# A change to a kernel

A Trainium2 kernel in raw Bass. Each change is traced through the code before it is run; then its result is given, and at the end why.

## The inputs

From the reference program:

~~~python
kernel_name = 'mk_flamingo_gated_d4_seqx_r8_32d3bf'
~~~

The reference program's inputs, by name, type and shape:

~~~text
x: float32 [8, 128, 512]
ctx_4096: float32 [8, 128, 512]
mask_BxSxS2_bk0: bool [8, 128, 128]
mask_1x1xSxS2_ff0: float32 [1, 1, 128, 128]
g_xattn: float32 [4]
g_ffn: float32 [4]
L0_xattn_Wq: float32 [512, 512]
L0_xattn_Wk: float32 [512, 128]
L0_xattn_Wv: float32 [512, 128]
L0_xattn_Wo: float32 [512, 512]
L0_ffn_A: float32 [8, 16, 512]
L0_ffn_B: float32 [8, 512, 16]
L0_ffn_Wr: float32 [8, 512]
L0_ffn_br: float32 [8]
L1_xattn_position_bias: float32 [32, 128, 128]
L1_xattn_ln_weight: float32 [512]
L1_xattn_w_q: float32 [4096, 512]
L1_xattn_w_k: float32 [4096, 512]
L1_xattn_w_v: float32 [4096, 512]
L1_xattn_w_out: float32 [512, 4096]
L1_ffn_W_base: float32 [512, 512]
L1_ffn_gate_W: float32 [8, 512]
L1_ffn_A: float32 [8, 8, 512]
L1_ffn_B: float32 [8, 512, 8]
L2_xattn_q_proj_w: float32 [4096, 512]
L2_xattn_k_proj_w: float32 [1024, 512]
L2_xattn_v_proj_w: float32 [1024, 512]
L2_xattn_o_proj_w: float32 [512, 4096]
L2_xattn_q_norm_w: float32 [128]
L2_xattn_k_norm_w: float32 [128]
L2_ffn_gate_w: float32 [1376, 512]
L2_ffn_up_w: float32 [1376, 512]
L2_ffn_down_w: float32 [512, 1376]
L2_ffn_gate_a: float32 [16, 512]
L2_ffn_gate_b: float32 [1376, 16]
L2_ffn_up_a: float32 [16, 512]
L2_ffn_up_b: float32 [1376, 16]
L2_ffn_down_a: float32 [16, 1376]
L2_ffn_down_b: float32 [512, 16]
L3_xattn_Wq: float32 [512, 4096]
L3_xattn_Wk: float32 [512, 512]
L3_xattn_Wv: float32 [512, 512]
L3_xattn_Wo: float32 [4096, 512]
L3_ffn_qweight: int32 [512, 384]
L3_ffn_weight_scale: float32 [512, 1]
L3_ffn_weight_zero_point: float32 [512, 1]
L3_ffn_bias: float32 [512]
~~~

## The kernel

This version passes the check below. Parts that the changes do not touch are left out, as marked.

~~~python
from contextlib import ExitStack
import numpy as np
import concourse.bass as bass
from concourse import mybir
F32 = mybir.dt.float32
F32R = mybir.dt.float32r
I32 = mybir.dt.int32
U8 = mybir.dt.uint8
U32 = mybir.dt.uint32
ALU = mybir.AluOpType
ACT = mybir.ActivationFunctionType
AX_X = mybir.AxisListType.X
P = 128
B = 8
D = 512
# ... lines 16 to 20 left out
RAW = 2
SPLIT_FIRST = 10
RING = 8
# ... lines 24 to 202 left out
def build(nc, x_in, ctx_t, mask, mask_add, gates, stream, lora_bias, position_bias, ln_weight,
          qk_norm, qweight, q_scale, q_zero, q_bias, out):
    ctx = ExitStack()
    with ctx:
# ... lines 207 to 226 left out
        w_hi = sb("w_hi", [P, RING, D], F32R)
        w_lo = sb("w_lo", [P, RING, D], F32R)
        raw = sb("raw", [P, RAW, D])
# ... lines 230 to 232 left out
        zero = sb("zero", [P, 1])
# ... lines 234 to 249 left out
        with ExitStack() as st:
            A0 = {
                "qT": sb("qT0", [P, 4, TOK], F32, st),
                "kz": sb("kz", [P, 4, B, 2 * P], F32, st),
                "kT": sb("kT0", [P, TOK], F32, st),
                "vT": sb("vT0", [P, TOK], F32, st),
                "va": sb("va", [P, B, 8, 17], F32, st),
# ... lines 257 to 264 left out
            with ExitStack() as first:
                A0["ctx_raw"] = sb("ctx_raw", [P, KT, TOK], F32, first)
            A0["pr"] = sb("shifted", [P, 3, 2 * D], F32, st)
            A0["pT"] = sb("pT0", [P, 2, D], F32, st)
# ... lines 269 to 281 left out
            A2["vc"] = sb("vc2", [P, B, P], F32, st)
            A2["sq"] = sb("sq2", [P, D], F32, st)
            A2["madd"] = sb("madd", [P, P], F32, st)
            A2["rq"] = sb("rq", [P, 4, 4], F32, st)
            A2["rk"] = sb("rk", [P, 2, 8], F32, st)
            A2["qk_w"] = sb("qk_w", [P, 2], F32, st)
        with ExitStack() as st:
            A3 = attention_buffers(st, 3)
            A3["kT"] = sb("kT3", [P, 4, B, 2 * P], F32, st)
            A3["v"] = sb("v3", [P, 2, B, D], F32, st)
            A3["vc"] = sb("vc3", [P, 2, B, P], F32, st)
            M3["sc"] = sb("q_sc", [P, KT], F32, st)
            M3["zp"] = sb("q_zp", [P, KT], F32, st)
        BUF = [A0, A1, A2, A3]
        def mixture_buffers(n):
            with ExitStack() as st:
                return {
                    "lgT": sb(f"lgT{n}", [P, TOK], F32, st), "lowT": sb(f"lowT{n}", [P, TOK], F32, st),
                    "pr": sb(f"pr{n}", [P, B, 8], F32, st), "pw": sb(f"pw{n}", [P, B, 8], F32, st),
                    "s1": sb(f"s1{n}", [P, B, 8], F32, st), "s2": sb(f"s2{n}", [P, B, 8], F32, st),
                    "ex": sb(f"ex{n}", [P, 8], F32, st), "red": sb(f"red{n}", [P, 2, B], F32, st),
                    "sx": sb(f"sx{n}", [P, B, P], F32, st), "hm": sb(f"hm{n}", [P, TOK], F32, st),
                    "h_hi": sb(f"h_hi{n}", [P, TOK], F32R, st), "h_lo": sb(f"h_lo{n}", [P, TOK], F32R, st),
                }
        LOGITS = {0: slice(0, 8), 1: slice(64, 72)}
        MIX = {0: mixture_buffers(0), 1: mixture_buffers(1)}
        with ExitStack() as st:
            M2 = {
                "low": sb("low", [P, TOK], F32R, st),
                "sg": sb("sg", [P, 2, HALF], F32, st), "hid": sb("hid", [P, 2, HALF], F32, st),
                "h_hi": sb("hid_hi", [P, 2, TOK], F32R, st), "h_lo": sb("hid_lo", [P, 2, TOK], F32R, st),
                "dl": sb("dl", [P, TOK], F32R, st),
            }
        def bank(name):
            return ctx.enter_context(nc.psum_tensor(name, [P, D], F32))
        four = ctx.enter_context(nc.psum_tensor("four", [P, 4, D], F32))
        J = [four[:, 0, :], four[:, 1, :]]
        S = [four[:, 2, :], four[:, 3, :]]
        T = bank("turned")
        V = bank("value")
        O = [bank("outp0"), bank("outp1")]
        TV = [T, V]
        KEY_BANKS = [S[1], J[1], J[0], S[0]]
        def piece_bank(layer, what):
            no = layer.piece[what]
            return KEY_BANKS[no % 4][:, :] if what[0] == "K" else J[no % 2][:, :]
        raw_in = [sem(f"raw_in{k}") for k in range(RAW)]
        w_hi_done = sem("w_hi_done")
        w_done = sem("w_done")
        w_free = sem("w_free")
        x_in_s = [sem("x_in0"), sem("x_in1")]
        gate_in, pb_in = sem("gate_in"), sem("pb_in")
        ctx_in = [sem(f"ctx_in{kt}") for kt in range(KT)]
        phase_in = {n: sem(f"phase_in{n}") for n in ("F0", "L1", "L2", "F3")}
        kz_in = [sem("kz_in_first"), sem("kz_in_rest")]
        setup_done = sem("setup_done")
        gate_done = sem("gate_done")
        ctx_hi_done, ctx_done = sem("ctx_hi_done"), sem("ctx_done")
        stored = sem("stored")
        ln_rows = sem("ln_rows")
        ln_turned = sem("ln_turned")
        ln_hi, ln_lo = sem("ln_hi"), sem("ln_lo")
        ln_tiny = sem("ln_tiny")
        ln_y = sem("ln_y")
        def sems(suffix, names):
            return {name: sem(name + suffix) for name in names.split()}
        common = "scores turned values proj outp j_out exp pT a_hi top inv g_inv a_lo x_acc"
        AS = [
            sems("_L0", "proj j_out vt v_rows wk cleared scores tiny sub exp turned pT values normed a_turned "
                        "a_hi a_lo outp x_acc"),
            sems("_L1", common + " seen masked clamp sum m_ready r2 added"),
            sems("_L2", common + " seen vc qss sq ksum newton rms k_turned k_out wqk"),
            sems("_L3", common + " vc"),
        ]
        FS = [
            sems("_F0", "proj low l_turned probs s_exp sx s_turned hm h_hi h_lo outp x_acc tiny"),
            sems("_F1", "proj low l_turned probs s_exp sx s_turned hm h_hi h_lo outp x_acc tiny"),
            sems("_F2", "proj low_hi low_lo silu hid h_hi h_lo lora dl dl_hi dl_lo outp x_acc"),
            sems("_F3", "codes wn w_turned wT_hi wT_lo outp biased x_acc"),
# ... lines 361 to 366 stand in the diff
        LN2 = 2
        ADDS = []
        for n in range(4):
            ADDS.append((AS[n]["x_acc"], len(ATT[n].tile)))
            ADDS.append((FS[n]["x_acc"], {0: B, 1: 2 * B, 2: HIDDEN_TILES * B, 3: B}[n]))
        def phase_start(eng, n):
            if n:
                eng.wait_ge(*ADDS[n - 1])
        def f32(ap):
            return ap.bitcast(F32)
        def tokens(b):
            return slice(b * P, (b + 1) * P)
        def half(t):
            return slice(t * HALF, (t + 1) * HALF)
        def newton_base(layer, what):
            return (RSQRT + 1) * B + RSQRT * (layer.rstd[what] - 1 - 2 * B)
        def chunk_no(layer, what):
            return CHUNK_AT[(layer.name, what)]
        @block.sync
        def _(sp):
            for k in range(RAW):
                sp.dma_start(raw[:, k, :], stream[k]).then_inc(raw_in[k], 16)
            def load(c, chunk_free):
                sp.wait_ge(w_done, chunk_free)
# ... lines 391 to 397 stand in the diff
                    for odd in range(2):
                        row, kv = 32 * a + 16 * odd, 2 * r + a // 2
                        sp.dma_start(A0["kz"][row:row + 16, r, :, odd * P:(odd + 1) * P],
                                     A0["kT"][16 * kv:16 * kv + 16, :].rearrange("p (b t) -> p b t", b=B))\
                            .then_inc(kz_in[min(r, 1)], 16)
            with sp.Fori(0, (STREAM_LEN - SPLIT_FIRST) // RAW) as it:
                for k in range(RAW):
                    sp.wait_ge(w_done, it * RAW + (SPLIT_FIRST - RAW + k + 1))
                    sp.dma_start(raw[:, k, :], stream[it * RAW + (SPLIT_FIRST + k)]).then_inc(raw_in[k], 16)
            for b in range(B):
                sp.wait_ge(FS[3]["x_acc"], b + 1)
                sp.dma_start(out[b], x[:, b, :]).then_inc(stored, 16)
            sp.wait_ge(stored, 16 * B)
        @block.gpsimd
        def _(pool):
            pool.memset(ident[:, :], 0.0).then_inc(setup_done, 1)
            pool.memset(ones[:, :], 1.0).then_inc(setup_done, 1)
            pool.memset(zero[:, :], 0.0).then_inc(setup_done, 1)
# ... lines 416 to 426 stand in the diff
            def split_next(k, it, first):
# ... lines 428 to 434 stand in the diff
                for k in range(RING):
                    split_next(k, it, 2 * RING)
        @block.tensor
        def _(pe):
            owed = [0]
            def mm(out_, l, r, start, stop):
                m = pe.matmul(out_, l, r, start=start, stop=stop, skip_group_check=True)
                return m
            def told(m):
                if owed[0]:
                    m.then_inc(w_free, 1)
                    owed[0] -= 1
                return m
            def mm3(out_, l, r, start, stop, last=False):
                for n, (a, b) in enumerate(((1, 0), (0, 1), (0, 0))):
                    m = mm(out_, l[a], r[b], start and n == 0, stop and n == 2)
                    if not (last and n == 2):
                        told(m)
                return m
            def ring(c, cols=slice(0, D)):
                s = c % RING
                return w_hi[:, s, cols], w_lo[:, s, cols]
            def acts(which, kt, cols):
                hi, lo = (xt_hi, xt_lo) if which == "x" else (ct_hi, ct_lo)
                return hi[:, kt, cols], lo[:, kt, cols]
            def by_feature(dst, c, which, t, kts=range(KT), last=False):
                for kt in kts:
                    m = mm3(dst, ring(c, tokens(kt)), acts(which, kt, half(t)),
                            kt == 0, kt == KT - 1, last and kt == kts[-1])
                return m
            def by_token(dst, cs, which, b, last=False):
                for kt in range(KT):
                    m = mm3(dst, acts(which, kt, tokens(b)), ring(cs[kt]),
                            kt == 0, kt == KT - 1, last and kt == KT - 1)
                return m
            def norm_tile(n, b):
                pe.wait_ge(ln_y if n == 2 else ln_rows, b + 1 if n == 2 else B * n + b + 1)
                if b >= 2:
                    pe.wait_ge(ln_hi, B * n + b - 1)
                    pe.wait_ge(ln_lo, B * n + b - 1)
                for kt in range(KT):
                    m = pe.transpose(TV[b % 2][:, tokens(kt)], probs[:, b % 2, tokens(kt)], ident[:, :])
                m.then_inc(ln_turned, 1)
            def wait_norm(n, tiles):
                pe.wait_ge(ln_hi, B * n + tiles)
                pe.wait_ge(ln_lo, B * n + tiles)
            def early(n, no):
                L, s = ATT[n], AS[n]
                kind, h, part = what = L.first[no]
                if no < 2:
                    pe.wait_ge(AS[n - 1]["j_out"], len(ATT[n - 1].evac))
                    if n == 1:
                        pe.wait_ge(AS[0]["sub"], ATT[0].UNITS)
                    if n == 3:
                        pe.wait_ge(AS[2]["rms"], len(ATT[2].rstd))
                else:
                    pe.wait_ge(s["j_out"], no - 1)
                dst = piece_bank(L, what)
                if kind == "k":
                    pe.wait_ge(w_done, chunk_no(L, (kind, h)) + 1)
                    m = by_feature(dst, chunk_no(L, (kind, h)), "c", part, last=True)
                    owed[0] += part
                else:
                    cs = [chunk_no(L, (kind, h, kt)) for kt in range(KT)]
                    pe.wait_ge(w_done, cs[-1] + 1)
                    m = by_token(dst, cs, "c", part, last=True)
                    if part == B - 1:
                        owed[0] += KT
                m.then_inc(s["proj"], 1)
            def narrow_heads():
                L, s, buf = ATT[0], AS[0], BUF[0]
                four_banks = J + S
                late_banks = [O[0], O[1], V, T]
                def query_piece(r, t):
                    c = CHUNK_AT[("L0", ("q", r))]
                    pe.wait_ge(w_done, c + 1)
                    wait_norm(0, (t + 1) * (B // 2))
                    if t == 0:
                        pe.wait_ge(s["j_out"], r + 1)
# ... lines 514 to 516 left out
                def scores(u):
# ... lines 518 to 522 left out
                    for a in range(4):
                        rows = slice(32 * a, 32 * a + 32)
                        m = mm(four_banks[a][:, 0:2 * P], buf["qT"][rows, r, tokens(b)],
                               buf["kz"][rows, r, b, :], True, True)
# ... lines 527 to 542 left out
                def values(g):
# ... lines 544 to 550 left out
                    for j in range(4):
                        o = (4 * no + j) * 17
                        m = mm((V, O[1])[side][:, o:o + 17], buf["pT"][:, g % 2, tokens(j)],
                               buf["va"][:, b, kv, :], True, True)
# ... lines 555 to 564 left out
                def output(b, part):
                    if part == 0:
                        pe.wait_ge(s["a_hi"], b + 1)
                        pe.wait_ge(s["a_lo"], b + 1)
                        pe.wait_ge(w_done, CHUNK_AT[("L0", ("o", 3))] + 1)
# ... lines 570 to 578 left out
                pe.wait_ge(w_done, c + 1)
# ... lines 580 to 624 left out
            def attention(n):
                L, s, buf = ATT[n], AS[n], BUF[n]
# ... lines 627 to 639 left out
                def chunk(what_f, k, it):
                    pe.wait_ge(w_done, at(L, lambda i: chunk_no(L, what_f(i)) + 1, k, it))
# ... lines 642 to 814 left out
            def f_chunk(n, c):
                no = CHUNK_AT[(f"F{n}", c)]
                pe.wait_ge(w_done, no + 1)
# ... lines 818 to 821 left out
            def mixture(n):
                s, buf, norm = FS[n], MIX[n], 2 * n + 1
                def piece(no, what, t):
                    c = f_chunk(n, (what,))
                    wait_norm(norm, (t + 1) * (B // 2))
                    if no == 2:
                        pe.wait_ge(AS[n + 1]["j_out"], ATT[n + 1].early)
# ... lines 829 to 875 left out
            def swiglu():
# ... lines 877 to 888 left out
                pe.wait_ge(AS[3]["j_out"], ATT[3].early)
                def gate_or_up(j, t, w):
# ... lines 891 to 900 left out
                    mm(dst, w_hi[:, lora % RING, tokens(w)], M2["low"][:, half(t)], False, True)\
                        .then_inc(s["proj"], 1)
                    owed[0] += t
                def down_low(j):
                    lora, last = CHUNK_AT[("F2", ("l", j))], j == HIDDEN_TILES - 1
                    w = w_hi[:, lora % RING, tokens(2)]
# ... lines 907 to 916 left out
                def down(j, tiles):
                    d = f_chunk(2, ("d", j))
                    for b in tiles:
# ... lines 920 to 922 left out
                        h = M2["h_hi"][:, j % 2, tokens(b)], M2["h_lo"][:, j % 2, tokens(b)]
                        if j < HIDDEN_TILES - 1:
                            mm3(O[b % 2][:, :], h, ring(d), True, True, last=True).then_inc(s["outp"], 1)
                            continue
                        mm3(O[b % 2][:, :], h, ring(d), True, False)
                        pe.wait_ge(s["dl_lo"], b // 4 + 1)
                        mm(O[b % 2][:, :], M2["dl"][:, tokens(b)], w_hi[:, CHUNK_AT[("F2", ("b",))] % RING, :],
                           False, True).then_inc(s["outp"], 1)
                    if B - 1 in tiles:
                        owed[0] += 1
                for j in range(HIDDEN_TILES):
                    for no, (t, w) in enumerate(((0, 0), (0, 1), (1, 0), (1, 1))):
                        gate_or_up(j, t, w)
                        if j and no == 0:
                            down_low(j - 1)
                        if j:
                            down(j - 1, range(2 * no, 2 * no + 2))
                down_low(HIDDEN_TILES - 1)
                pe.wait_ge(s["lora"], HIDDEN_TILES + 2)
                down(HIDDEN_TILES - 1, range(B))
                owed[0] += 1
            def quantised():
                s, norm = FS[3], 7
                for i in range(B + 2):
                    if i < B:
                        norm_tile(norm, i)
                    b = i - 2
                    if b < 0:
                        continue
                    wait_norm(norm, b + 1)
                    if b >= 2:
                        pe.wait_ge(s["x_acc"], b - 1)
                    for kt in range(KT):
                        m = mm3(O[b % 2][:, :], acts("x", kt, tokens(b)),
                                (M3["wT_hi"][:, kt, :], M3["wT_lo"][:, kt, :]),
                                kt == 0, kt == KT - 1, kt == KT - 1)
                    m.then_inc(s["outp"], 1)
            narrow_heads()
            mixture(0)
            attention(1)
            mixture(1)
            attention(2)
            swiglu()
            attention(3)
            quantised()
        @block.scalar
        def _(act):
            def copy(dst, src, scale=None):
                if scale is None:
                    return act.activation(dst, src, ACT.Copy)
                return act.activation(dst, src, ACT.Copy, scale=scale)
            def norm_hi(n, b):
                act.wait_ge(ln_turned, B * n + b + 1)
                copy(xt_hi[:, :, tokens(b)], TV[b % 2][:, :].rearrange("p (k t) -> p k t", k=KT))\
                    .then_inc(ln_hi, 1)
            def early_out(n, no):
                if no == 2:
                    early_out(n, 0)
                    early_out(n, 1)
                L, s, buf = ATT[n], AS[n], BUF[n]
                kind, h, part = what = L.first[no]
                act.wait_ge(s["proj"], no + 1)
                if kind == "k":
                    dst = buf["kT"][:, 0, half(part)]
                elif kind == "Vc":
                    dst = buf["v"][:, 0, part, :]
                else:
                    dst = buf["v"][:, part, 0:D]
                copy(dst, piece_bank(L, what)).then_inc(s["j_out"], 1)
            def narrow_heads():
                L, s, buf = ATT[0], AS[0], BUF[0]
                four_banks = J + S
                late_banks = [O[0], O[1], V, T]
                def query_out(r, t):
                    act.wait_ge(s["proj"], L.evac[("q", r, t)])
                    copy(buf["qT"][:, r, half(t)], (late_banks if t else four_banks)[r][:, :], 16.0 ** -0.5)\
                        .then_inc(s["j_out"], 1)
                def turned_out(g):
                    act.wait_ge(s["turned"], g + 1)
# ... lines 1002 to 1016 stand in the diff
                        o = copy(buf[to][:, :, 32 * r:32 * r + 32].rearrange("p c (k d) -> p c k d", k=2),
                                 w[:, c % RING, :].rearrange("p (c k j d) -> p c k j d", c=KT, k=2, j=4)[:, :, :, 0, :])
                o.then_inc(s["wk"], 1)
                for t in range(2):
                    act.wait_ge(s["proj"], 3 + t)
                    copy(buf["kT"][:, half(t)], S[t]).then_inc(s["j_out"], 1)
                for b in range(4):
                    norm_hi(0, b)
                for r in range(4):
                    query_out(r, 0)
                    norm_hi(0, 4 + r)
                for k in range(L.steps):
                    if k < 2:
                        query_out(2 * k, 1)
                        query_out(2 * k + 1, 1)
                    g, b = 2 * (k - 2), (k - 7) // 4
                    if 0 <= g < 2 * L.UNITS:
                        turned_out(g)
                    if k >= 7 and k % 4 == 3 and b < B:
                        act.wait_ge(s["a_turned"], b + 1)
                        if b:
                            act.wait_ge(s["outp"], b)
                        copy(buf["a_hi"][:, :], O[0][:, :]).then_inc(s["a_hi"], 1)
                    if 0 <= g < 2 * L.UNITS:
                        turned_out(g + 1)
                    if k < L.UNITS:
                        act.wait_ge(s["sub"], k + 1)
                        p = buf["pr"][:, k % 3, :]
                        act.activation(p, p, ACT.Exp).then_inc(s["exp"], 1)
            def attention(n):
                L, s, buf = ATT[n], AS[n], BUF[n]
                phase_start(act, 2 * n)
                if n == 1:
                    act.dma_start(buf["m8"][:, :, :], mask).then_inc(phase_in["L1"], 16)
                    act.dma_start(buf["ln_w"][:, :], ln_weight).then_inc(phase_in["L1"], 16)
                if n == 2:
                    act.dma_start(buf["madd"][:, :], mask_add).then_inc(phase_in["L2"], 16)
                    act.dma_start(buf["qk_w"][:, :], qk_norm).then_inc(phase_in["L2"], 16)
                q_scale_ = {3: float(P) ** -0.5}.get(n)
                def squares(what_f, src, k, it):
                    m = L.rstd[what_f(k)]
                    if 1 < m <= 2 * B + 1:
                        act.wait_ge(s["ksum"], m - 1)
                    elif m > 1:
                        act.wait_ge(s["qss"], at(L, lambda i: L.rstd[what_f(i)] - 1 - 2 * B, k, it))
                    act.activation(buf["sq"][:, :], src, ACT.Square).then_inc(s["sq"], 1)
                def leave_bank(what_f, k, it):
                    what = what_f(k)
                    kind, h, part = what
                    src = piece_bank(L, what)
                    by_tile = src.rearrange("p (b t) -> p b t", b=4)
                    act.wait_ge(s["proj"], at(L, lambda i: L.piece[what_f(i)], k, it))
                    if kind == "K":
                        squares(what_f, src, k, it)
                        return
                    if kind == "q" and n == 2:
                        squares(what_f, src, k, it)
                    scale = None
                    if kind == "q":
                        dst, scale = buf["qT"][:, h % 2, half(part)], q_scale_
                    elif kind == "k":
                        dst = buf["kT"][:, h % 2, half(part)]
                    elif kind == "v":
                        dst = buf["v"][:, part, :]
                    elif kind == "V":
                        dst = buf["v"][:, part, h * D:(h + 1) * D]
                    elif kind in ("Kc", "Kx"):
                        o = 0 if kind == "Kc" else P
                        dst, src = buf["kT"][:, h, 4 * part:4 * part + 4, o:o + P], by_tile
                    else:
                        dst = buf["v"][:, 0 if kind == "Vc" else 1, part, :]
                    copy(dst, src, scale).then_inc(s["j_out"], 1)
                def keys_out(what):
                    _, g, b = what
                    act.wait_ge(s["k_turned"], g * B + b + 1)
                    act.wait_ge(s["wqk"], 1)
                    act.activation(buf["kT"][:, 4 * g:4 * g + 4, tokens(b)],
                                   TV[b % 2][:, :].rearrange("p (h t) -> p h t", h=4),
                                   ACT.Copy, scale=buf["qk_w"][:, 0:1]).then_inc(s["k_out"], 1)
                for what in L.first[L.early:]:
# ... lines 1097 to 1099 left out
                    if what[0] == "w":
                        kt = what[2]
                        act.wait_ge(FS[3]["w_turned"], kt + 1)
                        copy(M3["wT_hi"][:, kt, :], S[kt % 2][:, :]).then_inc(FS[3]["wT_hi"], 1)
# ... lines 1104 to 1114 left out
                def turned_out(k, it):
                    if 1 <= k <= L.NU:
                        act.wait_ge(s["turned"], at(L, lambda i: i, k, it))
                        copy(buf["pT"][:, 0, :], T[:, :]).then_inc(s["pT"], 1)
                def step(k, it):
# ... lines 1120 to 1134 left out
                    if per and k % per == 1 and k < L.NU:
# ... lines 1136 to 1139 left out
                        if n == 2:
                            copy(buf["vc"][:, :, :], buf["v"][:, :, cols]).then_inc(s["vc"], 1)
                        else:
                            copy(buf["vc"][:, :, :, :].rearrange("p a b d -> p (a b) d"),
# ... lines 1144 to 1147 left out
                    if L.has_V(k):
                        act.wait_ge(s["values"], at(L, lambda i: i - L.lag_v + 1, k, it))
                        w = L.nb * P
                        copy(buf["a_hi"][:, 0:w], V[:, 0:w]).then_inc(s["a_hi"], 1)
# ... lines 1152 to 1154 left out
            def mixture(n):
# ... lines 1156 to 1160 left out
                def low_out(no):
                    act.wait_ge(s["proj"], no + 1)
                    copy(buf["lgT" if n == 0 and no < 2 else "lowT"][:, half(no % 2)], (S + J)[no][:, :]).then_inc(s["low"], 1)
# ... lines 1164 to 1175 left out
                for t in range(2):
                    act.wait_ge(s["hm"], t + 1)
                    copy(buf["h_hi"][:, half(t)], buf["hm"][:, half(t)]).then_inc(s["h_hi"], 1)
            def swiglu():
# ... lines 1180 to 1182 left out
                act.wait_ge(w_done, c + 1)
                for w in (w_hi, w_lo):
                    rows = w[:, c % RING, :].rearrange("p (k f) -> p k f", k=KT)
                    o = copy(rows[:, :, 64:128], rows[:, :, 0:64])
                o.then_inc(s["lora"], 1)
                for kind, i in NORM_ORDER[2]:
# ... lines 1189 to 1192 left out
                    else:
                        act.wait_ge(s["proj"], i + 1)
                        copy(M2["low"][:, half(i)], S[i][:, :]).then_inc(s["low_hi"], 1)
                def lora_rows(j):
                    c = CHUNK_AT[("F2", ("l", j) if j < HIDDEN_TILES else ("b",))]
                    act.wait_ge(w_done, c + 1)
                    slot = c % RING
                    if j == HIDDEN_TILES:
                        copy(w_hi[64:96, slot, :], w_hi[0:32, slot, :])
                        copy(w_hi[96:128, slot, :], w_lo[0:32, slot, :]).then_inc(s["lora"], 1)
                        return
                    copy(w_hi[64:128, slot, 0:2 * P], w_lo[0:64, slot, 0:2 * P])
                    copy(w_hi[:, slot, 2 * P + 64:2 * P + 96], w_lo[:, slot, 2 * P:2 * P + 32])
                    copy(w_hi[:, slot, 2 * P + 96:3 * P], w_hi[:, slot, 2 * P:2 * P + 32])\
                        .then_inc(s["lora"], 1)
                lora_rows(0)
                for j in range(HIDDEN_TILES):
                    for t in range(2):
# ... lines 1211 to 1221 left out
                        copy(M2["h_hi"][:, j % 2, half(t)], M2["hid"][:, t, :]).then_inc(s["h_hi"], 1)
                for t in range(2):
                    act.wait_ge(s["dl"], t + 1)
                    copy(M2["dl"][:, half(t)], TV[t][:, :]).then_inc(s["dl_hi"], 1)
# ... lines 1226 to 1229 left out
            for kt in range(KT):
                act.dma_start(A0["ctx_raw"][:, kt, :], ctx_t[kt]).then_inc(ctx_in[kt], 16)
# ... lines 1232 to 1235 left out
            for kt in range(KT):
                act.wait_ge(ctx_in[kt], 16)
                copy(ct_hi[:, kt, :], A0["ctx_raw"][:, kt, :]).then_inc(ctx_hi_done, 1)
# ... lines 1239 to 1249 left out
        def _(dve):
            def rsqrt_step(j, v, y, t):
                if j == 0:
                    return dve.tensor_scalar(t.bitcast(I32), v.bitcast(I32), 1, None, ALU.logical_shift_right)
                if j == 1:
                    return dve.tensor_scalar(y.bitcast(I32), t.bitcast(I32), -1.0, float(0x5F3759DF),
                                             ALU.mult, ALU.add)
                if j % 3 == 2:
                    return dve.tensor_tensor(t, y, y, ALU.mult)
                if j % 3 == 0:
                    return dve.scalar_tensor_tensor(out=t, in0=t, scalar=-0.5, in1=v, op0=ALU.mult, op1=ALU.mult)
                return dve.scalar_tensor_tensor(out=y, in0=t, scalar=1.5, in1=y, op0=ALU.add, op1=ALU.mult)
            def rsqrt(v, y, t, sem_, base, final):
                for j in range(RSQRT):
                    if j:
                        dve.wait_ge(sem_, base + j)
                    last = final is not None and j == RSQRT - 1
                    rsqrt_step(j, v, y, t).then_inc(final if last else sem_, 1)
                if final is None:
                    dve.wait_ge(sem_, base + RSQRT)
            LN_STEPS = 2 * B + 1 + RSQRT
            def tile_stats(n, b):
                if n == 0:
                    dve.wait_ge(x_in_s[b // 4], 16)
                elif n % 2:
                    L = ATT[n // 2]
                    dve.wait_ge(AS[n // 2]["x_acc"], max(t for (u, tb), t in L.tile.items() if tb == b))
                else:
                    dve.wait_ge(*ADDS[n - 1])
                dve.bn_stats(stats[:, b, :], x[:, b, :]).then_inc(ln_tiny, 1)
            def norm_stats(n, tiles=range(B)):
                for b in tiles:
                    tile_stats(n, b)
                norm_scale(range(B), LN_STEPS * n + B)
            def norm_scale(tiles, done):
                dve.wait_ge(ln_tiny, done)
                for b in tiles:
                    dve.bn_aggr(mv[:, b, :], stats[:, b, :]).then_inc(ln_tiny, 1)
                done = done + len(tiles)
                some = slice(tiles[0], tiles[-1] + 1)
                dve.wait_ge(ln_tiny, done)
                dve.tensor_scalar(nt[:, 0, some], mv[:, some, 1], EPS, None, ALU.add).then_inc(ln_tiny, 1)
                dve.wait_ge(ln_tiny, done + 1)
                rsqrt(nt[:, 0, some], rstd[:, some], nt[:, 1, some], ln_tiny, done + 1, None)
            def norm_rows(n, b):
                if b >= 2:
                    dve.wait_ge(ln_turned, B * n + b - 1)
                dve.tensor_scalar(probs[:, b % 2, :], x[:, b, :], mv[:, b, 0:1], rstd[:, b:b + 1],
                                  ALU.subtract, ALU.mult).then_inc(ln_rows, 1)
            def norm_lo(n, b):
                dve.wait_ge(ln_hi, B * n + b + 1)
                dve.tensor_tensor(xt_lo[:, :, tokens(b)], TV[b % 2][:, :].rearrange("p (k t) -> p k t", k=KT),
                                  f32(xt_hi[:, :, tokens(b)]), ALU.subtract).then_inc(ln_lo, 1)
            def narrow_heads():
                L, s, buf = ATT[0], AS[0], BUF[0]
                g = gate[:, 0:1]
                tiny = [0]
                def then(ins):
                    tiny[0] += 1
                    ins.then_inc(s["tiny"], 1)
                    dve.wait_ge(s["tiny"], tiny[0])
                def shifted(u):
                    src = four[:, :, 0:2 * P].rearrange("p a (e t) -> p a e t", e=2)
                    top_ = buf["top"][:, u % 2, :].rearrange("p (a e) -> p a e", a=4)
                    dve.wait_ge(s["scores"], u + 1)
                    then(dve.tensor_reduce(top_, src, AX_X, ALU.max))
                    if u >= 3:
                        dve.wait_ge(s["turned"], 2 * (u - 3) + 2)
                    elif u == 0:
                        dve.wait_ge(ctx_done, KT)
                    dve.tensor_tensor(buf["pr"][:, u % 3, :].rearrange("p (a e t) -> p a e t", a=4, e=2), src,
                                      top_.unsqueeze(3).to_broadcast([P, 4, 2, P]), ALU.subtract)\
                        .then_inc(s["sub"], 1)
                def normed(b, side):
                    no = 2 * b + side
                    dve.wait_ge(s["values"], 4 * no + 4)
                    v = (V, O[1])[side][:, 0:16 * 17].rearrange("p (h c) -> p h c", c=17)
                    inv_ = buf["inv"][:, side, :]
                    then(dve.reciprocal(inv_, v[:, :, 16]))
                    if b:
                        dve.wait_ge(s["a_turned"], b)
# ... lines 1331 to 1342 stand in the diff
                    if b + 1 < B:
                        norm_rows(0, b + 1)
                    norm_lo(0, b)
                dve.wait_ge(gate_done, 1)
                for k in range(L.steps):
                    if k < L.UNITS:
                        shifted(k)
                    if k >= 4 and k % 4 in (0, 2) and (k - 4) // 4 < B:
                        normed((k - 4) // 4, k % 4 // 2)
                    if k >= 7 and k % 4 == 3 and (k - 7) // 4 < B:
                        b = (k - 7) // 4
                        dve.wait_ge(s["a_hi"], b + 1)
                        dve.tensor_tensor(buf["a_lo"][:, :], O[0][:, :], f32(buf["a_hi"][:, :]), ALU.subtract)\
                            .then_inc(s["a_lo"], 1)
                    if k >= 9 and k % 4 == 1:
                        b = (k - 9) // 4
                        dve.wait_ge(s["outp"], b + 1)
                        dve.scalar_tensor_tensor(out=x[:, b, :], in0=O[0][:, :], scalar=g, in1=x[:, b, :],
                                                 op0=ALU.mult, op1=ALU.add).then_inc(s["x_acc"], 1)
                    if k >= 10 and k % 4 == 2:
                        tile_stats(1, (k - 10) // 4)
                tile_stats(1, B - 1)
            def attention(n):
                L, s, buf = ATT[n], AS[n], BUF[n]
                norm = 2 * n
                g = gate[:, n:n + 1]
                if n == 2:
                    dve.wait_ge(phase_in["L2"], 32)
                    dve.scalar_tensor_tensor(out=buf["qk_w"][:, 0:1], in0=buf["qk_w"][:, 0:1],
                                             scalar=float(P) ** 0.5, in1=buf["qk_w"][:, 1:2],
                                             op0=ALU.mult, op1=ALU.mult).then_inc(s["wqk"], 1)
                def key_rows(what):
                    m = L.rstd[what]
                    pair, second = (m - 1) // 2, (m - 1) % 2
                    dve.wait_ge(s["sq"], m)
                    dve.tensor_reduce(nt[:, 2, 4 * second:4 * second + 4],
                                      buf["sq"][:, :].rearrange("p (h d) -> p h d", h=4), AX_X, ALU.add)\
                        .then_inc(s["ksum"], 1)
                    if not second:
                        return
                    base = (RSQRT + 1) * pair
                    dve.wait_ge(s["ksum"], m)
                    dve.tensor_scalar(nt[:, 0, :], nt[:, 2, :], P * EPS, None, ALU.add).then_inc(s["newton"], 1)
                    dve.wait_ge(s["newton"], base + 1)
                    rk = buf["rk"][:, pair % 2, :]
                    rsqrt(nt[:, 0, :], rk, nt[:, 1, :], s["newton"], base + 1, None)
                    for j, no in enumerate((m - 1, m)):
                        if no > 2:
                            dve.wait_ge(s["k_turned"], no - 2)
                        dve.tensor_tensor(probs[:, (no - 1) % 2, :].rearrange("p (h d) -> p h d", h=4),
                                          KEY_BANKS[no % 4][:, :].rearrange("p (h d) -> p h d", h=4),
                                          rk[:, 4 * j:4 * j + 4].unsqueeze(2).to_broadcast([P, 4, P]), ALU.mult)\
                            .then_inc(s["rms"], 1)
                def query_rstd(what_f, k, it, steps=(0, RSQRT + 1)):
                    _, h, part = what_f(k)
                    src = J[(L.piece[what_f(k)] + 1) % 2][:, 0:8].rearrange("p (j a) -> p j a", a=2)[:, :, 0]
                    base = at(L, lambda i: newton_base(L, what_f(i)), k, it)
                    for j in range(*steps):
                        if j == 0:
                            dve.wait_ge(s["qss"], at(L, lambda i: L.rstd[what_f(i)] - 2 * B, k, it))
                            o = dve.tensor_scalar(nt[:, 0, 0:4], src, P * EPS, None, ALU.add)
                        else:
                            dve.wait_ge(s["newton"], base + j)
                            o = rsqrt_step(j - 1, nt[:, 0, 0:4], buf["rq"][:, 2 * (h % 2) + part, :],
                                           nt[:, 1, 0:4])
                        o.then_inc(s["rms"] if j == RSQRT else s["newton"], 1)
                def rows(b):
                    norm_rows(norm, b)
                    if n == 1:
                        rms_rows(s, buf, b, g)
                normed = False
                for what in L.first:
                    if what[0] == "K":
                        key_rows(what)
                        if L.rstd[what] % 2 == 0:
                            tile_stats(norm, L.rstd[what] // 2 - 1)
                    elif what == ("w", 0, 0):
                        dequantise()
                    elif what[0] == "w":
# ... lines 1422 to 1441 left out
                def add_tiles(k, it, tiles=range(B), after=lambda j: None):
                    for j, b in enumerate(L.batches(k - L.lag_o)):
# ... lines 1444 to 1452 left out
                        dve.scalar_tensor_tensor(out=x[:, b, :], in0=O[no_f(k) % 2][:, :], scalar=scale,
                                                 in1=x[:, b, :], op0=ALU.mult, op1=ALU.add)\
# ... lines 1455 to 1464 left out
                def step(k, it):
# ... lines 1466 to 1468 left out
                    if k < L.NU:
# ... lines 1470 to 1477 left out
                        if n == 1:
                            hh = at(L, lambda i: i // L.U, k, it)
                            pb = buf["pb"][:, hh:hh + 1, :] if it is None else buf["pb"][:, bass.ds(hh, 1), :]
                            dve.tensor_tensor(pr, bank_, pb.to_broadcast([P, 4, P]), ALU.add).then_inc(s["seen"], 1)
                            dve.wait_ge(s["seen"], at(L, lambda i: i + 1, k, it))
                            b0 = L.batches(k)[0]
                            dve.tensor_tensor(pr, pr, buf["m"][:, b0:b0 + 4, :], ALU.add).then_inc(s["masked"], 1)
# ... lines 1485 to 1489 left out
                        elif n == 2:
                            dve.wait_ge(s["rms"], at(L, lambda i: L.rstd[("q", i // L.U, i % 2)], k, it))
                            for j in range(4):
                                o = dve.scalar_tensor_tensor(
                                    out=pr[:, j, :], in0=bank_[:, j, :],
                                    scalar=buf["rq"][:, 2 * (h % 2) + k % 2, j:j + 1],
                                    in1=buf["madd"][:, :], op0=ALU.mult, op1=ALU.add)
# ... lines 1497 to 1544 left out
            def rms_scale(s):
# ... lines 1546 to 1550 left out
                dve.tensor_scalar(nt[:, 0, :], nt[:, 1, :], EPS, None, ALU.add).then_inc(s["r2"], 1)
                dve.wait_ge(s["r2"], 3)
                rsqrt(nt[:, 0, :], nt[:, 2, :], nt[:, 1, :], s["r2"], 3, None)
            def rms_rows(s, buf, b, g):
                dve.wait_ge(ln_rows, B * LN2 + b + 1)
                dve.scalar_tensor_tensor(out=x[:, b, :], in0=probs[:, b % 2, :], scalar=g, in1=x[:, b, :],
                                         op0=ALU.mult, op1=ALU.add).then_inc(s["added"], 1)
# ... lines 1558 to 1592 left out
            def mixture(n):
# ... lines 1594 to 1601 left out
                def over_experts(v):
                    return v.unsqueeze(2).to_broadcast([P, B, 8])
# ... lines 1604 to 1613 left out
                if n == 0:
                    then(dve.tensor_tensor(pr, logits, buf["ex"][:, :].unsqueeze(1).to_broadcast([P, B, 8]),
                                           ALU.add))
# ... lines 1617 to 1620 left out
                def add_out(no, b, before=None):
# ... lines 1622 to 1624 left out
                    dve.scalar_tensor_tensor(out=x[:, b, :], in0=O[b % 2][:, :], scalar=g, in1=x[:, b, :],
                                             op0=ALU.mult, op1=ALU.add).then_inc(s["x_acc"], 1)
                dve.wait_ge(s["s_exp"], 1)
                then(dve.tensor_reduce(red, pr, AX_X, ALU.add))
# ... lines 1629 to 1633 left out
                else:
                    order = buf["ex"][:, :].unsqueeze(1).to_broadcast([P, B, 8])
# ... lines 1636 to 1644 left out
                    then(dve.scalar_tensor_tensor(out=pw, in0=s1, scalar=-4.0, in1=pr, op0=ALU.mult, op1=ALU.add))
                    pick(s2, s2)
                    then(dve.tensor_tensor(s1, s1, s2, ALU.add))
                    then(dve.tensor_tensor(pw, pr, s1, ALU.mult))
                    then(dve.tensor_reduce(red, pw, AX_X, ALU.add))
# ... lines 1650 to 1653 left out
                for b in range(B):
                    o = dve.tensor_copy(buf["sx"][:, b, 0:8 * rank].rearrange("p (e r) -> p e r", e=8),
                                        pw[:, b, :].unsqueeze(2).to_broadcast([P, 8, rank]))
# ... lines 1657 to 1713 left out
            def add_tile(s, g, no, b):
# ... lines 1715 to 1717 left out
                dve.scalar_tensor_tensor(out=x[:, b, :], in0=O[b % 2][:, :], scalar=g, in1=x[:, b, :],
                                         op0=ALU.mult, op1=ALU.add).then_inc(s["x_acc"], 1)
            def quantised():
# ... lines 1721 to 1723 left out
                def add(b):
                    dve.wait_ge(s["outp"], b + 1)
                    dve.wait_ge(s["biased"], b + 1)
                    dve.scalar_tensor_tensor(out=x[:, b, :], in0=O[b % 2][:, :], scalar=g, in1=x[:, b, :],
                                             op0=ALU.mult, op1=ALU.add).then_inc(s["x_acc"], 1)
                def after(b):
                    dve.scalar_tensor_tensor(out=x[:, b, :], in0=M3["bias"][:, :], scalar=g, in1=x[:, b, :],
                                             op0=ALU.mult, op1=ALU.add).then_inc(s["biased"], 1)
                    if b >= 2:
                        add(b - 2)
                norm_all(norm, after)
                for b in range(B - 2, B):
                    add(b)
# ... lines 1737 to 1852 left out
~~~

## The check

Each version is built for the chip and then run in the instruction-level simulator with its race detector on. The run must end, and the outputs must be finite and agree with the reference within bounds. A version can fail by a data race, a semaphore race, a deadlock, NaN or inf, wrong values, a read of memory that it has not written, or a refusal by the build. The simulator fills memory that was never written with NaN and refuses most reads of bytes that still belong to an earlier tile.

## Change 1, to the kernel above

~~~diff
--- before.py
+++ after.py
@@ -361,6 +361,7 @@
         ]
         block = ctx.enter_context(nc.Block())
         SETUP = 4
+        HI_BY_ACT = range(2, 7)
         KEY_LAG = 3
         DENSE_AHEAD = 6
         RSQRT = 11
@@ -391,7 +392,7 @@
                 sp.dma_start(raw[:, c % RAW, :], stream[c]).then_inc(raw_in[c % RAW], 16)
             for c in range(RAW, SPLIT_FIRST):
                 load(c, c - RAW + 1)
-            sp.wait_ge(AS[0]["cleared"], 1)
+            sp.wait_ge(AS[0]["cleared"], 3)
             sp.wait_ge(AS[0]["j_out"], 4)
             for r in range(4):
                 for a in range(4):
@@ -416,11 +417,12 @@
             pool.wait_ge(setup_done, 3)
             pool.affine_select(out=ident[:, :], in_=ident[:, :], compare_op=ALU.not_equal, fill=1.0,
                                base=0, pattern=[[-1, P]], channel_multiplier=1).then_inc(setup_done, 1)
-            def split(k, chunk_raw, chunk_hi):
+            def split(k, chunk_raw, chunk_hi, hi_by_act=False):
                 pool.wait_ge(raw_in[k % RAW], chunk_raw)
-                pool.tensor_tensor(w_hi[:, k, :], raw[:, k % RAW, :], zero[:, :].to_broadcast([P, D]),
-                                   ALU.add)\
-                    .then_inc(w_hi_done, 1)
+                if not hi_by_act:
+                    pool.tensor_tensor(w_hi[:, k, :], raw[:, k % RAW, :], zero[:, :].to_broadcast([P, D]),
+                                       ALU.add)\
+                        .then_inc(w_hi_done, 1)
                 pool.wait_ge(w_hi_done, chunk_hi)
                 pool.tensor_tensor(w_lo[:, k, :], raw[:, k % RAW, :], f32(w_hi[:, k, :]), ALU.subtract)\
                     .then_inc(w_done, 1)
@@ -428,7 +430,9 @@
                 pool.wait_ge(w_free, it * RING + (first + k - RING + 1))
                 split(k, it * (16 * RING // RAW) + 16 * ((first + k) // RAW + 1), it * RING + (first + k + 1))
             for k in range(RING):
-                split(k, 16 * (k // RAW + 1), k + 1)
+                split(k, 16 * (k // RAW + 1), k + 1, k in HI_BY_ACT)
+                if k == 1:
+                    pool.memset(A0["kz"][:, 2:4, :, :], 0.0).then_inc(AS[0]["cleared"], 1)
             for k in range(RING):
                 split_next(k, 0, RING)
             with pool.Fori(0, STREAM_LEN // RING - 2) as it:
@@ -1002,15 +1006,22 @@
                     if g >= 2:
                         act.wait_ge(s["values"], g - 1)
                     copy(buf["pT"][:, g % 2, :], T[:, :]).then_inc(s["pT"], 1)
+                def weights_hi(k):
+                    act.wait_ge(raw_in[k % RAW], 16 * (k // RAW + 1))
+                    copy(w_hi[:, k, :], raw[:, k % RAW, :]).then_inc(w_hi_done, 1)
+                weights_hi(2)
                 for t in range(2):
                     act.wait_ge(s["proj"], t + 1)
                     copy(buf["vT"][:, half(t)], J[t]).then_inc(s["j_out"], 1)
+                weights_hi(3)
                 act.wait_ge(s["vt"], 1)
-                act.wait_ge(s["cleared"], 2)
+                act.wait_ge(s["cleared"], 3)
                 for t in range(2):
                     copy(buf["va"][:, 4 * t:4 * t + 4, :, 0:16],
                          TV[t][:, :].rearrange("p (b h d) -> p b h d", b=4, h=8)).then_inc(s["v_rows"], 1)
                 for r in range(4):
+                    if r < 3:
+                        weights_hi(4 + r)
                     c = CHUNK_AT[("L0", ("k", r))]
                     act.wait_ge(w_done, c + 1)
                     for w, to in ((w_hi, "wk_hi"), (w_lo, "wk_lo")):
@@ -1331,12 +1342,12 @@
                     dve.tensor_tensor(buf["an"][:, side * 2 * P:(side + 1) * 2 * P].rearrange("p (h d) -> p h d", d=16),
                                       v[:, :, 0:16], inv_.unsqueeze(2).to_broadcast([P, 16, 16]), ALU.mult)\
                         .then_inc(s["normed"], 1)
-                dve.memset(buf["kz"][:, :, :, :], 0.0).then_inc(s["cleared"], 1)
-                dve.memset(buf["va"][:, :, :, :], 1.0).then_inc(s["cleared"], 1)
+                dve.memset(buf["kz"][:, 0:2, :, :], 0.0).then_inc(s["cleared"], 1)
                 for kt in range(KT):
                     dve.wait_ge(ctx_hi_done, kt + 1)
                     dve.tensor_tensor(ct_lo[:, kt, :], buf["ctx_raw"][:, kt, :], f32(ct_hi[:, kt, :]),
                                       ALU.subtract).then_inc(ctx_done, 1)
+                dve.memset(buf["va"][:, :, :, :], 1.0).then_inc(s["cleared"], 1)
                 norm_stats(0)
                 norm_rows(0, 0)
                 for b in range(B):
~~~

### Trace

1. The hunks in order.
 - Adds `HI_BY_ACT = range(2, 7)`, so k = 2, 3, 4, 5, 6.
 - The SP wait before the `kz` DMAs goes from `cleared` 1 to 3.
 - `split` gains `hi_by_act`, which skips the Pool write of `w_hi[:, k, :]` and its `w_hi_done` increment.
 - The first RING loop passes the flag, and after k == 1 Pool clears `kz[:, 2:4]` and increments `cleared`.
 - Act gains `weights_hi(k)`, which waits on `raw_in`, writes `w_hi` and increments `w_hi_done`. It is called for 2, 3, then 4, 5, 6. Its `cleared` wait goes from 2 to 3.
 - DVE clears only `kz[:, 0:2]` first, and the `va` memset moves behind the four `ct_lo` subtractions.

2. The `cleared` counts. Increments: DVE `kz` 0:2, Pool `kz` 2:4, DVE `va`, three in all. Both printed waits ask for 3, which is the total, so no subset meets them whatever order they land in. The two `kz` memsets cover r = 0..1 and r = 2..3, together the four of the shape `[P, 4, B, 2 * P]`. SP overwrites rows of `kz` only after 3. Act writes `va[..., 0:16]` only after 3, leaving column 16 at 1.0. A Pool memset into SBUF is an engine and memory the Trainium skill allows. These accesses close on the two lines with 3.

3. Can the moved `va` memset stall a cycle? DVE reaches it after `ctx_hi_done` 1..4. Act makes those in its ctx loop, ahead of the printed `narrow_heads` body. Pool reaches its memset after `split(1)`, which depends only on the first two raw loads and on its own increments. Act's wait for 3 therefore does not depend on anything Act issues later. No cycle there.

4. Do Act's waits for the raw chunks deadlock with Pool? SP's `load(c, c - RAW + 1)` waits `w_done >= c - 1`, then loads into slot c % 2.
 - `weights_hi(2)`: `raw_in[0] >= 32`, needs chunk 2, needs `w_done` 1 (lo of 0).
 - `weights_hi(3)`: `raw_in[1] >= 32`, needs `w_done` 2 (lo of 1).
 - `weights_hi(4)`: `raw_in[0] >= 48`, needs `w_done` 3 (lo of 2), which waits `w_hi_done` 3, given by hi 2, already issued.
 - `weights_hi(5)`: `raw_in[1] >= 48`, needs `w_done` 4 (lo of 3).
 - `weights_hi(6)`: `raw_in[0] >= 64`, needs `w_done` 5 (lo of 4).
 - Pool does k = 7 itself, on `raw_in[1] >= 64`, which needs `w_done` 6.
 Each need lies behind an earlier copy in Act order. The `w_done >= c + 1` waits between them depend on `CHUNK_AT`, whose table is left out. At r they are safe if c is at most 4 + r for r < 3. The printed lines do not give c.

5. Is raw overwritten while Act still reads it? The next load of the slot waits for `w_done` of that chunk, its lo waits `w_hi_done >= k + 1`, and Act's copy increments that on completion. This holds as long as count k + 1 really means that hi 0..k are all complete. That premise needs its own test, because the increments now come from two engines.

6. Which increments can meet each `w_hi_done` wait? Before the change only Pool incremented it, in its own order. Now hi 0 and 1 come from Pool, hi 2..6 from Act, and hi 7 onwards from Pool.
 - Wait 1 in `split(0)`: Act's first increment needs raw chunk 2, so `w_done` 1, so lo of 0, which comes after this wait. Only hi 0 can meet it.
 - Wait 2 in `split(1)`: Pool issues hi 1 and then waits for 2. Act's hi 2 requires `raw_in[0] >= 32`. That needs only SP's `wait_ge(w_done, 1)` and the DMA, so lo of 0. Nothing in the chain lo 0, `w_done` 1, SP load 2, `raw_in[0]` 32, Act copy 2 passes through hi 1 or through the wait itself. So `w_hi_done` can be 2 from hi 0 plus hi 2, with hi 1 still in flight or not started.

7. Does anything earlier in Act's queue order hi 2 behind hi 1? The call `weights_hi(2)` stands before `act.wait_ge(s["proj"], t + 1)`. The printed lines before it wait on `ctx_in`, a DMA semaphore. Lines 1232 to 1235 and 1239 to 1249 are left out. No printed line of Act waits on `w_hi_done` or on `w_done` 2 before this call. By contrast hi 3 needs `w_done` 2, which is behind lo 1 and so behind wait 2. The gap is one chunk wide: RAW is 2, so chunk 2 depends on split 0 but not on split 1.

8. How would it show? In time, Pool starts hi 1 directly after lo 0 if raw chunk 1 is there, while chunk 2 needs a DMA, whose fixed cost the Trainium skill's DMA page puts near 2 µs. The usual schedule therefore has hi 1 first and values come out right. But raw chunk 1 arrives by an independent DMA on `raw_in[1]`. Time is not an order. If hi 2 counts first, `w_lo[:, 1]` is taken from a `w_hi[:, 1]` that is not complete, since the Trainium skill says consecutive Pool instructions are not a barrier between cores. The root is a wait met by either of two unordered increments.

9. Remaining waits on this count.
 - Wait 3 in `split(2)`: after a sound wait 2, hi 3 follows hi 2 in Act's strict FIFO, so the third increment is hi 2.
 - Waits 4 to 7: each next Act increment is later in the same queue, so counts are ordered.
 - Wait 8: Pool's hi 7 is issued after its wait for 7 in `split(6)`, and Act makes no more, so only hi 7 meets it.
 - `split_next(0)` onwards is Pool alone.
 The fault is confined to k = 1.

10. Operands. `copy(w_hi[:, k, :], raw[:, k % RAW, :])` is an Act Copy from F32 to F32R in SBUF, [128, 512] each, like the `ct_hi` copy. Both operands start at partition 0 and are element-aligned. The bytes of `raw` are written by the DMA that the wait counts. No new allocation appears, so no space sum is needed.

11. Weighing. `cleared`, raw reuse and the operands hold, and no cycle shows in the printed lines. The wait for `w_hi_done` 2 in `split(1)` can be met by Pool's hi 1 or by Act's hi 2, with no line ordering Act's increment after that wait. A detector that checks orders rather than times should report it on the semaphore, ahead of the data race on `w_hi[:, 1]` that follows from it. The forecast is a semaphore race; a pass remains possible if the detector judges only the schedule that ran.

Verdict before the run: it fails with a semaphore race (chance of passing: 24 in 100).

### Result

The version failed with a semaphore race.

~~~text
SemaphoreRace: Activation (I-10854) increments semaphore 102:w_hi_done from 2 to 3 and is not ordered after Pool (I-164)'s wait for it >= 2, which can be met by Pool (I-162) (incremented it to 2) and also by this update: on hardware the wait may pass after either.
~~~

## Trying a fix

Step 6 found it: Pool (I-164) is the wait for 2 in `split(1)`, Pool (I-162) is hi 1, and Activation (I-10854) is `weights_hi(2)`, counting 2 to 3. Act's first increment must follow hi 0 and hi 1; Act's strict order covers its later ones.

~~~diff
--- before.py
+++ after.py
@@ -1010,4 +1010,5 @@
                     act.wait_ge(raw_in[k % RAW], 16 * (k // RAW + 1))
                     copy(w_hi[:, k, :], raw[:, k % RAW, :]).then_inc(w_hi_done, 1)
+                act.wait_ge(w_hi_done, 2)
                 weights_hi(2)
                 for t in range(2):
~~~

Only hi 0 and hi 1 can bring `w_hi_done` to 2 before Act passes the new wait, so Act's increment follows both increments that `split(1)` counts. Pool makes these two without help from Act's chunk copies, so no cycle arises. Waits 3 to 8 keep their order from step 9. What remains is a second fault behind the first, likely only through the left-out chunk table or buffer lines. Chance of passing: 90 in 100.

The patched version passed the check.

The pass confirms that ordering hi 2 behind hi 0 and hi 1 is enough for `split(1)`; the patched version was not run on a chip. The patch cures the fault and keeps all five Act copies. It gives up any overlap of hi 2, and of the Act work queued behind it, with Pool's hi 1. The handover back to Pool at hi 7 needs no mending, since the wait for 7 precedes it.

## Why change 1 failed

By the rule for counting waits, an increment that a wait did not count is safe when ordered after that wait or after the increments it counted. Before the change Pool made every `w_hi_done` increment in its own order. Harm on a chip is unclear: lo 1 could start with hi 1 not signalled, but both operands start at partition 0, so each core reads what it wrote.

The trace in hindsight. The forecast of a semaphore race was right, and steps 6 and 7 decided it. The run took the usual order that step 8 described.

Step 8 wrongly rests its harm on "since the Trainium skill says consecutive Pool instructions are not a barrier between cores". The skill's warning concerns partitions that a different core wrote; hi 1 and lo 1 both start at partition 0, so the reader is the core that wrote.

Step 7 had left-out Act lines open; the message settles that none gives the order. Step 4's "Each need lies behind an earlier copy in Act order" fails for hi 2 and hi 3: they need lo 0 and lo 1, which rest on Pool's own hi 0 and hi 1. Step 3's place of the ctx loop and step 4's values of c rested on unprinted lines; the patched version's pass shows no deadlock. The data race that step 11 adds was not reported. The patched version orders hi 2 after hi 1, not after lo 1, and that was enough.

To carry over. When increments of one counting semaphore come from more than one engine, check for each wait that every increment it does not count is ordered after that wait, or after the increments that it counts.
